# A change to a kernel

A Trainium2 kernel in raw Bass for eight cores. Each change is traced through the code before it is run; then its result is given, and at the end why.

## The inputs

From the reference program:

~~~python
kernel_name = 'mk_adj_preln_d4_adj_r2_ec4d1a'
~~~

The reference program's inputs, by name, type and shape, before any split over the cores:

~~~text
x: float32 [8, 1024, 128]
adj: int32 [8, 1024, 1024]
nodemask: float32 [8, 1024]
L0_gnn_weight: float32 [3, 128, 128]
L0_gnn_w_ih: float32 [384, 128]
L0_gnn_w_hh: float32 [384, 128]
L0_gnn_b_ih: float32 [384]
L0_gnn_b_hh: float32 [384]
L1_gnn_Wq: float32 [128, 128]
L1_gnn_Wk: float32 [128, 128]
L1_gnn_Wv: float32 [128, 128]
L1_gnn_Wo: float32 [128, 128]
L1_gnn_bo: float32 [128]
L2_gnn_W: float32 [128, 128]
L2_gnn_a: float32 [256, 1]
L3_gnn_W: float32 [128, 128]
L3_gnn_a: float32 [256, 1]
~~~

## The kernel

This version passes the check below. Parts that the changes do not touch are left out, as marked.

~~~python
from contextlib import ExitStack
from itertools import zip_longest
import concourse.bass as bass
from concourse import mybir
F32, BF16, F16, I32 = mybir.dt.float32, mybir.dt.bfloat16, mybir.dt.float16, mybir.dt.int32
ACT = mybir.ActivationFunctionType
ALU = mybir.AluOpType
P = 128
G, N, D = 8, 1024, 128
T = N // P
HALF = N // 2
TH = T // 2
LAYERS = 3
HEADS, HD = 8, 16
PAIRS = HEADS // 2
SLOT = 32
Q_BLOCKS = (0, 0, 1, 0, 2, 1)
K_BLOCKS = (0, 1, 0, 2, 0, 1)
ROWS = HD * len(Q_BLOCKS)
PARTS = 3
SLOPE = 0.2
EPS = 1e-5
NO_EDGE = -float(2 ** 100)
LOWEST = -3.0e38
LOW_F2 = -float(2 ** 70)
YBUFS, GBUFS = 8, 4
STEPS = 2 * T
RELUS_AHEAD = 4
TOP_AT = 5
NORM_FIRST = 3
WARM_START, WARM_QKV, WARM_SCORES, WARM_NORM, WARM_HALF, WARM_MAXIMA = 21, 14, 8, 20, 10, 9
WEXT = D + 3
PER_BANK = 3
STAGES = T
H_SCALE = float(2 ** 12)
PROBS = 16
OW = 132
GRU_COLS = {"ident": P, "wih_t": 3 * D, "w0_t": LAYERS * D, "whh_t": 3 * D, "bih": 3, "bhh": 3}
LATE_COLS = {"gat_wt": 2 * D, "gat_a": 4, "gat_arep": 4 * P, "wq": D, "wk": D, "wv": D, "wo": D, "wo_last": 2 * D,
             "bo": D, "slot_sum": P}
def columns_of(tile, widths):
    at = 0
    for width in widths.values():
        yield tile[:, at:at + width]
        at += width
def build(nc, x, adj, adj_t, nodemask, gru_pack, late_pack, gat_w, out):
    with ExitStack() as ctx:
        def sb(name, shape, dt=F32):
            return ctx.enter_context(nc.sbuf_tensor(name, shape, dt))
        def sem(name):
            return ctx.enter_context(nc.semaphore(name))
# ... lines 52 to 64 left out
        identb_s = sb("identb_s", [P, P], BF16)
        minus_s = sb("minus_s", [PARTS, P], BF16)
        alone_col = sb("alone_col", [P, T], BF16)
        alone_row = sb("alone_row", [1, N], BF16)
# ... lines 69 to 85 left out
        q_rows = sb("q_rows", [P, HEADS, N], BF16)
        k_rows = sb("k_rows", [P, HEADS, N], BF16)
        qp = sb("qp", [P, PARTS, N], BF16)
        kp = sb("kp", [P, PARTS, N], BF16)
        vp = sb("vp", [P, T, HEADS, SLOT])
        rowmax = sb("rowmax", [P, PAIRS, 2 * T])
        maxrest = sb("maxrest", [P, 2, 2 * T])
# ... lines 93 to 98 left out
        junk = h_parts[:, :, :].bitcast(BF16)
        wh = sb("wh", [P, T, OW])
        fcol = sb("fcol", [P, T, 3])
        mf2 = sb("mf2", [P, T]); gx = sb("gx", [P, T]); gm = sb("gm", [P, T])
        rinv = sb("rinv", [P, T])
        psum = ctx.enter_context(nc.psum_tensor("banks", [P, 8, HALF], F32))
        halves = (slice(0, HALF), slice(HALF, N))
        quarters = (slice(0, HALF // 2), slice(HALF // 2, HALF))
        def two_banks(k):
            return psum[:, k:k + 2, :].rearrange("p a b -> p (a b)")
        workn = work[:, :, :].rearrange("p (a b) n -> p a (b n)", b=2)
        h_hi, h_lo = (h_parts[:, p, :] for p in range(2))
        wfold_s = q_rows[:, 0:LAYERS, 0:2 * 3 * D].bitcast(F32)
        result = ctxn[:, 0:2, :].rearrange("p a n -> p (a n)")
        aggT, rT, zT, tT, nT, wT, zhT = (workn[:, k, :] for k in range(1, 8))
        hs = workn[:, 5, :]
        ctx_all = xn[:, :, :].rearrange("p t d -> p (t d)")
        f1row = qp[:, 0:2, :].rearrange("p a n -> p (a n)").bitcast(F32)
        gy, gp = work[:, 0:YBUFS, :], work[:, YBUFS:YBUFS + GBUFS, :]
        gup, gexp = work[:, 12:14, :], work[:, 14:16, :]
        bank_a, bank_b = ((0, 1), (2, 3)), ((2, 3), (0, 1))
        wh_banks = tuple((b[0], b[1], a[0]) for a, b in zip(bank_a, bank_b))
        WH_BANKS = len(wh_banks[0])
        f1_bank, f2_bank = (4, 7), (5, 6)
        last_sums, spread = 7, (4, 5, 6, 7)
        def score_bank(u):
            return (4, 7)[u % 2] if u < T else (4, 7, 5, 6)[u % 4]
        def sums(k, half):
            b = (bank_b, bank_a)[half][k][0]
            return psum[:, b:b + 2, 0:2 * OW].rearrange("p b (t c) -> p b t c", c=OW)
        gru_in, late_in = sem("gru_in"), sem("late_in")
        consts_ready, filled_s, folded, wfold_psum, wfold_ready = (
            sem(n) for n in ("consts_ready", "filled", "folded", "wfold_psum", "wfold_ready"))
        CONSTS, FILLS = 3, 7
        edge_ready, noedge_t_ready = sem("edge_ready"), sem("noedge_t_ready")
        x_in, stored = sem("x_in"), sem("stored")
        names = ("chain var_ready rstd_ready norm_ready turned hT_ready "
                 "hs_ready hnat_ready hi_ready lo_ready agg_ready aggT_ready hn_ready r_ready "
                 "n_ready z_ready rT_ready zT_ready wT_ready t_ready nT_ready h_ready back_ready "
                 "proj_ready part1_ready rest_ready part2_ready part3_ready rows0_in keys0_in rows_in maxpart_ready maxrow_ready rowmax_done "
                 "slot_ready slot_free v_psum v_ready score_ready prob_ready pv_done pair_saved "
                 "wh_psum wh_ready f2_ready f1_psum f1_ready fcol_saved alone_ready alone_psum alone_saved "
                 "small less_one top_ready top_psum toprow_ready gscore_ready relu_ready arg_ready gprob_ready "
                 "gpv_step gout_ready elu_out result_ready mask_in divided ctx_in rcp_ready spread_ready last_divided wo_ready gfold_ready").split()
        S = {n: sem(n) for n in names}
        stage_in = [sem(f"stage_in{k}") for k in range(STAGES)]
        stage_used = [sem(f"stage_used{k}") for k in range(STAGES)]
        max_in = [sem(f"max_in{hp}") for hp in range(PAIRS)]
        def row_uses(hp):
            return [("row", hp, t, a) for t in range(T) for a in range(2)] + [("max", hp)]
        pair_uses = []
        for hp in range(PAIRS):
            uses = row_uses(hp + 1) if hp + 1 < PAIRS else []
            pair_uses.append(uses + ([("sum", hp - 1)] if hp >= 1 else []))
        slot_order = row_uses(0) + sum(pair_uses, []) + [("sum", PAIRS - 1), ("wo",)]
        slot_at = {u: n for n, u in enumerate(slot_order)}
        def slot_bank(n):
            return 2 * (n % 4) if n < 2 * T else 2 * (n % 2)
        block = ctx.enter_context(nc.Block())
        gru_loads = [(gru_s[:], gru_pack)]
        late_loads = [(late_s[:], late_pack), (gw_s[:, :, 0:D], gat_w)]
        FIRST_PAIR, OTHER_PAIRS = slice(0, 2), slice(2, HEADS)
        def rows_of(eng, heads, keys, parts, landed):
            blocks, src, dst = ((Q_BLOCKS, qp, q_rows), (K_BLOCKS, kp, k_rows))[keys]
            for part in parts:
                eng.wait_ge(S[("part1_ready", "part2_ready", "part3_ready")[part]], 2 * (keys + 1))
                for n, p in enumerate(blocks):
                    if p == part:
                        eng.dma_start(dst[n * HD:(n + 1) * HD, heads, :], src[HD * heads.start:HD * heads.stop, part, :]
                                      ).then_inc(S[landed], 16)
        @block.sync
        def _(sp):
            sp.dma_start(xs[:, :, :], x).then_inc(x_in, 16)
            for dst, src in gru_loads:
                sp.dma_start(dst, src).then_inc(gru_in, 16)
            for n in range(2 * T):
                k, t = n % STAGES, n % T
                if n == T:
                    for dst, src in late_loads:
                        sp.dma_start(dst, src).then_inc(late_in, 16)
                if n >= STAGES:
                    sp.wait_ge(stage_used[k], 1)
                sp.dma_start(stage[:, k, :], (adj, adj_t)[n // T][t * P:(t + 1) * P, :]).then_inc(stage_in[k], 16)
            sp.dma_start(mask_s[:, :], nodemask).then_inc(S["mask_in"], 16)
            rows_of(sp, FIRST_PAIR, 0, range(PARTS), "rows0_in")
            rows_of(sp, FIRST_PAIR, 1, range(1, PARTS), "rows0_in")
            for keys in range(2):
                rows_of(sp, OTHER_PAIRS, keys, range(PARTS), "rows_in")
            def contexts(hp):
                sp.wait_ge(S["divided"], hp + 1)
                for j in range(4):
                    row = (2 * hp + j // 2) * HD
                    sp.dma_start(ctx_all[row:row + HD, halves[j % 2]], ctxn[SLOT * j:SLOT * j + HD, hp, :]).then_inc(S["ctx_in"], 16)
            for hp in range(PAIRS):
                sp.wait_ge(S["maxrow_ready"], hp + 1)
                for p in range(PARTS):
                    sp.dma_start(q_rows[ROWS + p:ROWS + p + 1, 2 * hp:2 * hp + 2, :],
                                 maxrow[p * 2 * T:(p + 1) * 2 * T, hp % 2, :]).then_inc(max_in[hp], 16)
                if hp >= 2:
                    contexts(hp - 2)
            contexts(PAIRS - 2)
            for h in range(2):
                sp.wait_ge(S["result_ready"], h + 1)
                sp.dma_start(out[:, h * TH:(h + 1) * TH, :],
                             result[:, halves[h]].rearrange("p (t d) -> p t d", t=TH)).then_inc(stored, 16)
            sp.wait_ge(stored, 2 * 16)
        @block.gpsimd
        def _(pool):
            norms = [0]
            def deviations(*hs):
                for h in hs:
                    c = slice(h * TH, (h + 1) * TH)
                    norms[0] += 1
                    pool.wait_ge(S["var_ready"], norms[0])
                    pool.tensor_tensor(rstd[:, c], var[:, c], minus_half[:, c], ALU.pow).then_inc(S["rstd_ready"], 1)
            pool.memset(qp[:, 0, 0:HALF], 1.0).then_inc(filled_s, 1)
            pool.memset(minus_half[:], -0.5).then_inc(filled_s, 1)
            pool.wait_ge(filled_s, 2)
            deviations(0, 1)
            filled = 2
            for dst, value in ((vp[:, :, :, :], 0.0), (vp[:, :, :, HD:HD + 1], 1.0),
                               (k_rows[ROWS:ROWS + SLOT, :, :], -1.0), (wh[:, :, D:OW], 1.0), (minus_s[:], -1.0)):
                pool.wait_ge(filled_s, filled)
                pool.memset(dst, value).then_inc(filled_s, 1)
                filled += 1
            for n in range(T, 2 * T):
                k, t = n % STAGES, n % T
                pool.wait_ge(stage_in[k], 16 * (n // STAGES + 1))
                pool.tensor_scalar(noedge_t[:, t, :], stage[:, k, :], 0.0, NO_EDGE, ALU.is_le, ALU.mult
                                   ).then_inc(noedge_t_ready, 1)
            deviations(0, 1)
            rows_of(pool, FIRST_PAIR, 1, (0,), "keys0_in")
            deviations(0, 1)
            for h in range(2):
                pool.wait_ge(S["norm_ready"], 2 * T + (h + 1) * TH)
                x_h = xs[:, h * TH:(h + 1) * TH, :]
                pool.tensor_scalar(x_h, x_h, 1.0, None, ALU.subtract).then_inc(S["less_one"], 1)
            deviations(0, 1)
        @block.vector
        def _(dve):
            v = nc.vector
            links = [0]
            def link(ins):
                links[0] += 1
                ins.then_inc(S["chain"], 1)
                dve.wait_ge(S["chain"], links[0])
            def chain():
                at = [0]
                def mark(ins):
                    links[0] += 1
                    ins.then_inc(S["chain"], 1)
                    at[0] = links[0]
                def before():
                    dve.wait_ge(S["chain"], at[0])
                return mark, before
            norms = [0]
            def normalise_steps(h, summed=False):
                ts = range(h * TH, (h + 1) * TH)
                c = slice(h * TH, (h + 1) * TH)
                mark, before = chain()
                if not summed:
                    for t in ts:
                        last = v.bn_stats(stats[:, t, :], xs[:, t, :])
                    mark(last)
                    yield
                    before()
                for t in ts:
                    last = v.bn_aggr(mv[:, t, :], stats[:, t, :])
                mark(last)
                yield
                before()
                v.tensor_scalar(var[:, c], mv[:, c, 1], EPS, None, ALU.add).then_inc(S["var_ready"], 1)
                norms[0] += 1
                n = norms[0]
                yield
                dve.wait_ge(S["rstd_ready"], n)
                for t in ts:
                    v.tensor_scalar(xn[:, t, :], xs[:, t, :], mv[:, t, 0:1], rstd[:, t:t + 1],
                                    ALU.subtract, ALU.mult).then_inc(S["norm_ready"], 1)
            def normalise(*hs, summed=False):
                for _ in zip_longest(*(normalise_steps(h, summed) for h in hs)):
                    pass
            def flat(tiles, h):
                return tiles[:, h * TH:(h + 1) * TH, :].rearrange("p t d -> p (t d)")
            dve.wait_ge(x_in, 16)
            normalise(0, 1)
            for h in range(2):
                dve.wait_ge(S["norm_ready"], TH * (h + 1))
                v.tensor_scalar(hs[:, halves[h]], flat(xn, h), 0.0, H_SCALE, ALU.max, ALU.mult).then_inc(S["hs_ready"], 1)
            dve.wait_ge(gru_in, 16 * len(gru_loads))
            v.tensor_copy(identb_s[:], ident_s[:]).then_inc(consts_ready, 1)
            v.tensor_tensor(brz_s[:], bih_s[:], bhh_s[:], ALU.add).then_inc(consts_ready, 1)
            dve.wait_ge(consts_ready, 2)
            v.tensor_scalar(nbz_s[:], brz_s[:, 1:2], -1.0, None, ALU.mult).then_inc(consts_ready, 1)
            for t in range(T):
                dve.wait_ge(stage_in[t], 16)
                v.tensor_scalar(edge01[:, t, :], stage[:, t, :], 0.0, None, ALU.not_equal).then_inc(edge_ready, 1)
                if t == 0:
                    for h in range(2):
                        dve.wait_ge(S["hi_ready"], h + 1)
                        v.tensor_tensor(h_lo[:, halves[h]], hs[:, halves[h]], h_hi[:, halves[h]], ALU.subtract
                                        ).then_inc(S["lo_ready"], 1)
            def no_edges(*ts):
                for t in ts:
                    v.tensor_scalar(noedge[:, t, :], stage[:, t, :], 0.0, NO_EDGE, ALU.is_le, ALU.mult
                                    ).then_inc(stage_used[t], 1)
            no_edges(*range(0, 4))
            for l in range(LAYERS):
                for h in range(2):
                    c = halves[h]
                    if l:
                        dve.wait_ge(S["hi_ready"], 2 * l + h + 1)
                        v.scalar_tensor_tensor(out=h_lo[:, c], in0=psum[:, h, :], scalar=H_SCALE, in1=h_hi[:, c],
                                               op0=ALU.mult, op1=ALU.subtract).then_inc(S["lo_ready"], 1)
                if l:
                    no_edges(*range(2 + 2 * l, 4 + 2 * l))
                for h in range(2):
                    c = halves[h]
                    dve.wait_ge(S["rT_ready"], 2 * l + h + 1)
                    dve.wait_ge(S["hn_ready"], 2 * l + h + 1)
                    link(v.scalar_tensor_tensor(out=tT[:, c], in0=psum[:, h, :], scalar=bhh_s[:, 2:3], in1=rT[:, c],
                                                op0=ALU.add, op1=ALU.mult))
                    dve.wait_ge(S["n_ready"], 2 * l + h + 1)
                    v.tensor_tensor(tT[:, c], psum[:, 2 + h, :], tT[:, c], ALU.add).then_inc(S["t_ready"], 1)
                    dve.wait_ge(S["zT_ready"], 2 * l + h + 1)
                    link(v.tensor_tensor(zhT[:, c], zT[:, c], hT[:, c], ALU.mult))
                    dve.wait_ge(S["nT_ready"], 2 * l + h + 1)
                    dve.wait_ge(S["wT_ready"], 2 * l + h + 1)
                    link(v.tensor_tensor(tT[:, c], nT[:, c], wT[:, c], ALU.mult))
                    v.tensor_tensor(hT[:, c], tT[:, c], zhT[:, c], ALU.add).then_inc(S["h_ready"], 1)
            for h in range(2):
                dve.wait_ge(S["back_ready"], h + 1)
                link(v.tensor_tensor(flat(xs, h), psum[:, h, :], flat(xs, h), ALU.add))
            normalise(0, 1)
            def rest_of(n):
                part, c, scale = (qp, kp)[n // 2], halves[n % 2], (HD ** -0.5, 1.0)[n // 2]
                dve.wait_ge(S["part1_ready"], n + 1)
                v.scalar_tensor_tensor(out=workn[:, n // 2, c], in0=psum[:, n, :], scalar=scale, in1=part[:, 0, c],
                                       op0=ALU.mult, op1=ALU.subtract).then_inc(S["rest_ready"], 1)
            def third_of(n):
                part, c = (qp, kp)[n // 2], halves[n % 2]
                dve.wait_ge(S["part2_ready"], n + 1)
                v.tensor_tensor(part[:, 2, c], workn[:, n // 2, c], part[:, 1, c], ALU.subtract).then_inc(S["part3_ready"], 1)
            for n in range(4):
                rest_of(n)
            for n in range(4):
# ... lines 345 to 374 left out
            def last_contexts():
# ... lines 376 to 378 left out
                link(v.reciprocal(rcp[:], psum[:, last_sums, 0:4 * TH]))
                v.tensor_copy(rl[:].rearrange("p (c r) -> p c r", r=SLOT), rcp[:, :, None].to_broadcast([P, 4 * TH, SLOT])
                              ).then_inc(S["rcp_ready"], 1)
                def divide(i):
                    c = slice(i * P, (i + 1) * P)
                    dve.wait_ge(S["spread_ready"], i + 1)
                    v.tensor_tensor(ctxn[:, hp, c], pvs[:, hp % 2, c], psum[:, spread[i], 0:P], ALU.mult).then_inc(S["last_divided"], 1)
                def add(i):
                    dve.wait_ge(S["wo_ready"], i + 1)
                    x_i = xs[:, i:T:TH, :]
                    link(v.tensor_tensor(x_i, psum[:, i, 0:2 * P].rearrange("p (h d) -> p h d", h=2), x_i, ALU.add))
                    for t in (i, i + TH):
                        last = v.bn_stats(stats[:, t, :], xs[:, t, :])
                    return last
# ... lines 393 to 397 left out
            def cut_maxima(hp):
                c = [maxpart[:, hp % 2, p * 2 * T:(p + 1) * 2 * T] for p in range(PARTS)]
                rest = maxrest[:, hp % 2, :]
                dve.wait_ge(S["slot_free"], slot_at[("row", hp, T - 1, 1)] + 1)
                link(v.tensor_copy(c[0], rowmax[:, hp, :]))
                link(v.tensor_tensor(rest, rowmax[:, hp, :], c[0], ALU.subtract))
                link(v.tensor_copy(c[1], rest))
                v.tensor_tensor(c[2], rest, c[1], ALU.subtract).then_inc(S["maxpart_ready"], 1)
            dve.wait_ge(noedge_t_ready, T)
            for use in slot_order[:-2]:
                if use[0] == "max":
                    cut_maxima(use[1])
                empty(use)
            dve.wait_ge(S["slot_free"], slot_at[("row", 0, T - 1, 1)] + 1)
            v.tensor_scalar(alone_col[:], rowmax[:, 0, 0:T], NO_EDGE / 2, NO_EDGE, ALU.is_lt, ALU.mult
                            ).then_inc(S["alone_ready"], 1)
            dve.wait_ge(late_in, 16 * len(late_loads))
            link(v.tensor_tensor(xs[:, :, :], xs[:, :, :], bo_s[:, None, :].to_broadcast([P, T, D]), ALU.add))
            last_contexts()
            normalise(0, 1, summed=True)
            for k in range(2):
                def row_maxima(t):
                    v.tensor_tensor_reduce(junk[:, t % 2, :], two_banks(f2_bank[0]), noedge[:, t, :], 1.0, LOW_F2,
                                           ALU.add, ALU.max, mf2[:, t:t + 1]).then_inc(S["rowmax_done"], 1)
                def maxima(half):
                    c = slice(half * TH, (half + 1) * TH)
                    part = [top_parts[:, c, p] for p in range(PARTS)]
                    dve.wait_ge(S["rowmax_done"], k * T + (half + 1) * TH)
                    dve.wait_ge(S["fcol_saved"], WH_BANKS * (k + 1))
                    v.tensor_scalar(gm[:, c], mf2[:, c], SLOPE, None, ALU.mult).then_inc(S["small"], 1)
                    link(v.scalar_tensor_tensor(out=gx[:, c], in0=mf2[:, c], scalar=1.0 - SLOPE, in1=fcol[:, c, 0],
                                                op0=ALU.mult, op1=ALU.add))
                    dve.wait_ge(S["small"], 2 * k + half + 1)
                    link(v.scalar_tensor_tensor(out=gx[:, c], in0=gx[:, c], scalar=0.0, in1=gm[:, c], op0=ALU.max, op1=ALU.add))
                    link(v.tensor_copy(part[0], gx[:, c]))
                    link(v.tensor_tensor(gx[:, c], gx[:, c], part[0], ALU.subtract))
                    link(v.tensor_copy(part[1], gx[:, c]))
                    v.tensor_tensor(part[2], gx[:, c], part[1], ALU.subtract).then_inc(S["top_ready"], 1)
                def exponent(u):
                    dve.wait_ge(S["gscore_ready"], k * STEPS + u + 1)
                    dve.wait_ge(S["relu_ready"], k * STEPS + u + 1)
                    y = gy[:, u % YBUFS, :]
                    v.scalar_tensor_tensor(out=y, in0=psum[:, score_bank(u), :], scalar=fcol[:, u % T, 2:3], in1=y,
                                           op0=ALU.add, op1=ALU.add).then_inc(S["arg_ready"], 1)
                def epilogue_steps(half):
                    c = slice(half * TH, (half + 1) * TH)
                    o = sums(k, half)
                    mark, before = chain()
                    dve.wait_ge(S["gpv_step"], k * STEPS + (half + 1) * T)
                    mark(v.reciprocal(rinv[:, c].rearrange("p (b t) -> p b t", b=2), o[:, :, :, D]))
                    yield
                    before()
                    if k == 0:
                        dve.wait_ge(S["mask_in"], 16)
                        mark(v.tensor_tensor(rinv[:, c], rinv[:, c], mask_s[:, c], ALU.mult))
                        yield
                        before()
                    for b in range(2):
                        last = v.tensor_tensor(gup[:, half, b * 2 * D:(b + 1) * 2 * D].rearrange("p (t d) -> p t d", t=2),
                                               o[:, b, :, 0:D], rinv[:, half * TH + 2 * b:half * TH + 2 * b + 2, None].to_broadcast([P, 2, D]),
                                               ALU.mult)
                    last.then_inc(S["gout_ready"], 1)
                    yield
                    dve.wait_ge(S["gout_ready"], 2 * k + half + 1)
                    x_h = flat(xs, half)
                    if k == 0:
                        dve.wait_ge(S["less_one"], half + 1)
                        mark(v.scalar_tensor_tensor(out=x_h, in0=gup[:, half, :], scalar=0.0, in1=x_h, op0=ALU.max, op1=ALU.add))
                        yield
                        before()
                        dve.wait_ge(S["elu_out"], half + 1)
                        mark(v.scalar_tensor_tensor(out=x_h, in0=gexp[:, half, :], scalar=1.0, in1=x_h, op0=ALU.min, op1=ALU.add))
                        yield
                        before()
                    else:
                        v.scalar_tensor_tensor(out=result[:, halves[half]], in0=gup[:, half, :], scalar=0.0, in1=x_h,
                                               op0=ALU.max, op1=ALU.add).then_inc(S["result_ready"], 1)
                dve.wait_ge(S["f2_ready"], 2 * (k + 1))
                for t in range(TH):
                    if t >= 2:
                        dve.wait_ge(S["rowmax_done"], k * T + t - 1)
                    row_maxima(t)
                maxima(0)
                for t in range(TH, TH + 1):
                    dve.wait_ge(S["rowmax_done"], k * T + t - 1)
                    row_maxima(t)
                first_half = epilogue_steps(0)
                for u in range(STEPS):
                    exponent(u)
                    if u in (0, 2, 3):
                        t = TH + 1 + (0, 2, 3).index(u)
                        dve.wait_ge(S["rowmax_done"], k * T + t - 1)
                        row_maxima(t)
                    elif u == 4:
                        maxima(1)
                    elif u == T + 4:
                        for _ in range(3 if k == 0 else 2):
                            next(first_half, None)
                    elif u in (T + 5, T + 6):
                        next(first_half, None)
                for _ in first_half:
                    pass
                next_norm = normalise_steps(0) if k == 0 else iter(())
                for _ in range(NORM_FIRST):
                    next(next_norm, None)
                for _ in zip_longest(next_norm, epilogue_steps(1)):
                    pass
                if k == 0:
                    normalise(1)
        @block.scalar
        def _(act):
            a = nc.scalar
            def turn_in(k, banks=(0, 1), hs=(0, 1)):
                for h in hs:
                    act.wait_ge(S["turned"], 2 * k + h + 1)
                    a.activation(hT[:, h * HALF:(h + 1) * HALF], psum[:, banks[h], :], ACT.Relu).then_inc(S["hT_ready"], 1)
            for h in range(2):
                act.wait_ge(S["hs_ready"], h + 1)
                a.copy(h_hi[:, halves[h]], hs[:, halves[h]]).then_inc(S["hi_ready"], 1)
            turn_in(0)
            act.wait_ge(wfold_psum, 1)
            for l in range(LAYERS):
                a.copy(wfold_s[:, l, :], psum[:, 4 + l, 0:3 * D]).then_inc(wfold_ready, 1)
            act.wait_ge(consts_ready, 3)
            act.wait_ge(filled_s, FILLS)
            for l in range(LAYERS):
                if l:
                    for h in range(2):
                        act.wait_ge(S["hnat_ready"], 2 * (l - 1) + h + 1)
                        a.activation(h_hi[:, halves[h]], psum[:, h, :], ACT.Copy, scale=H_SCALE).then_inc(S["hi_ready"], 1)
                for h in range(2):
                    c = halves[h]
                    act.wait_ge(S["agg_ready"], 2 * l + h + 1)
                    a.activation(aggT[:, c], psum[:, 2 + h, :], ACT.Copy, scale=1.0 / H_SCALE).then_inc(S["aggT_ready"], 1)
                    act.wait_ge(S["r_ready"], 2 * l + h + 1)
                    a.activation(rT[:, c], psum[:, 4 + h, :], ACT.Sigmoid, bias=brz_s[:, 0:1]).then_inc(S["rT_ready"], 1)
                    act.wait_ge(S["z_ready"], 2 * l + h + 1)
                    a.activation(zT[:, c], psum[:, 6 + h, :], ACT.Sigmoid, bias=brz_s[:, 1:2]).then_inc(S["zT_ready"], 1)
                    a.activation(wT[:, c], psum[:, 6 + h, :], ACT.Sigmoid, bias=nbz_s[:], scale=-1.0).then_inc(S["wT_ready"], 1)
                    act.wait_ge(S["t_ready"], 2 * l + h + 1)
                    a.activation(nT[:, c], tT[:, c], ACT.Tanh, bias=bih_s[:, 2:3]).then_inc(S["nT_ready"], 1)
            act.wait_ge(folded, 1)
            for k in range(2):
                a.activation(warep_s[:, k, 0, :], psum[:, 6 + k, 0:P], ACT.Copy, scale=1.0 - SLOPE).then_inc(S["gfold_ready"], 1)
                a.copy(warep_s[:, k, 1, :], psum[:, 6 + k, P:2 * P]).then_inc(S["gfold_ready"], 1)
                a.activation(gw_s[:, k, D:D + 2], psum[:, 6 + k, 2 * P:2 * P + 2], ACT.Copy, scale=1.0 - SLOPE
                             ).then_inc(S["gfold_ready"], 1)
                a.activation(gw_s[:, k, D + 2:D + 3], psum[:, 6 + k, 2 * P + 1:2 * P + 2], ACT.Copy, scale=SLOPE
                             ).then_inc(S["gfold_ready"], 1)
            turn_in(1)
            def first_of(n):
                act.wait_ge(S["proj_ready"], n + 1)
                a.activation((qp, kp)[n // 2][:, 0, halves[n % 2]], psum[:, n, :], ACT.Copy,
                             scale=(HD ** -0.5, 1.0)[n // 2]).then_inc(S["part1_ready"], 1)
            def second_of(n):
                act.wait_ge(S["rest_ready"], n + 1)
                a.copy((qp, kp)[n // 2][:, 1, halves[n % 2]], workn[:, n // 2, halves[n % 2]]).then_inc(S["part2_ready"], 1)
            for n in range(4):
                first_of(n)
            for n in range(4):
                second_of(n)
            act.wait_ge(S["v_psum"], 2)
            a.copy(vp[:, :, :, 0:HD], two_banks(4).rearrange("p (t h d) -> p t h d", t=T, h=HEADS)).then_inc(S["v_ready"], 1)
            act.wait_ge(noedge_t_ready, T)
            for hp in range(PAIRS):
                for u in range(4 * T):
                    n = 4 * T * hp + u
                    act.wait_ge(S["score_ready"], n + 1)
                    if n >= PROBS:
                        act.wait_ge(S["pv_done"], (n - PROBS) // 4 + 1)
                    a.activation(work[:, n % PROBS, :], psum[:, 4 + n % 3, :], ACT.Exp).then_inc(S["prob_ready"], 1)
                    if hp >= 1 and u == 3:
                        act.wait_ge(S["pv_done"], T * hp)
                        if hp >= 3:
                            act.wait_ge(S["slot_free"], slot_at[("sum", hp - 3)] + 1)
                        a.copy(pvs[:, (hp - 1) % 2, :], psum[:, 7, :]).then_inc(S["pair_saved"], 1)
            act.wait_ge(S["pv_done"], T * PAIRS)
            act.wait_ge(S["slot_free"], slot_at[("sum", PAIRS - 3)] + 1)
            a.copy(pvs[:, (PAIRS - 1) % 2, :], psum[:, 7, :]).then_inc(S["pair_saved"], 1)
            act.wait_ge(S["alone_psum"], 1)
            a.copy(alone_row[:], psum[0:1, 7, :].bitcast(BF16)).then_inc(S["alone_saved"], 1)
            for k in range(2):
                turn_in(2 + k, bank_a[k], (0, 1) if k == 0 else (1,))
                def projected(b):
                    tiles = slice(b * PER_BANK, min((b + 1) * PER_BANK, T))
                    n = tiles.stop - tiles.start
                    return tiles, psum[:, wh_banks[k][b], 0:n * WEXT].rearrange("p (t c) -> p t c", c=WEXT)
                def columns(b):
                    act.wait_ge(S["wh_psum"], WH_BANKS * k + b + 1)
                    tiles, o = projected(b)
                    a.copy(fcol[:, tiles, :], o[:, :, D:WEXT]).then_inc(S["fcol_saved"], 1)
                def states(b):
                    tiles, o = projected(b)
                    a.copy(wh[:, tiles, 0:D], o[:, :, 0:D]).then_inc(S["wh_ready"], 1)
                for h in range(2):
                    act.wait_ge(S["f1_psum"], 2 * k + h + 1)
                    a.copy(f1row[:, halves[h]], psum[:, f1_bank[h], :]).then_inc(S["f1_ready"], 1)
                def relu(u):
                    if u >= YBUFS:
                        act.wait_ge(S["gprob_ready"], k * STEPS + u - YBUFS + 1)
                    a.activation(gy[:, u % YBUFS, :], f1row[:, halves[u // T]], ACT.Relu, bias=fcol[:, u % T, 1:2]
                                 ).then_inc(S["relu_ready"], 1)
                def top_rows(half):
                    act.wait_ge(S["top_psum"], 2 * k + half + 1)
                    a.copy(top_row[:, halves[half]], psum[0:PARTS, bank_a[k][1], :].bitcast(BF16)[:, 0:HALF]
                           ).then_inc(S["toprow_ready"], 1)
                columns(0)
                act.wait_ge(S["f1_ready"], 2 * (k + 1))
                act.wait_ge(S["fcol_saved"], WH_BANKS * k + 1)
                for u in range(2):
                    relu(u)
                for b in range(1, WH_BANKS):
                    columns(b)
                for b in range(WH_BANKS):
                    states(b)
                act.wait_ge(S["fcol_saved"], WH_BANKS * (k + 1))
                for u in range(2, RELUS_AHEAD - 1):
                    relu(u)
                top_rows(0)
                relu(RELUS_AHEAD - 1)
                for u in range(STEPS):
                    act.wait_ge(S["arg_ready"], k * STEPS + u + 1)
                    if u >= GBUFS:
                        act.wait_ge(S["gpv_step"], k * STEPS + u - GBUFS + 1)
                    a.activation(gp[:, u % GBUFS, :], gy[:, u % YBUFS, :], ACT.Exp).then_inc(S["gprob_ready"], 1)
                    if u == TOP_AT:
                        top_rows(1)
                    if u + RELUS_AHEAD < STEPS:
                        relu(u + RELUS_AHEAD)
                    if k == 0 and u == T + 5:
                        act.wait_ge(S["gout_ready"], 1)
                        a.activation(gexp[:, 0, :], gup[:, 0, :], ACT.Exp).then_inc(S["elu_out"], 1)
                if k == 0:
                    turn_in(3, bank_a[1], (0,))
                    act.wait_ge(S["gout_ready"], 2)
                    a.activation(gexp[:, 1, :], gup[:, 1, :], ACT.Exp).then_inc(S["elu_out"], 1)
        @block.tensor
        def _(pe):
            mm = nc.tensor.matmul
            def keep_warm(n, bank, source=edge01[:, 0, :]):
                for _ in range(n):
                    mm(psum[:, bank, :], source[:, 0:P], source[:, 0:HALF], start=True, stop=True)
            def turn_out(k, banks=(0, 1), hs=(0, 1)):
                for h in hs:
                    for t in range(TH):
                        pe.wait_ge(S["norm_ready"], k * T + h * TH + t + 1)
                        last = nc.tensor.transpose(psum[:, banks[h], t * P:(t + 1) * P], xn[:, h * TH + t, :], ident_s[:])
                    last.then_inc(S["turned"], 1)
            pe.wait_ge(filled_s, 1)
            keep_warm(WARM_START, 2, qp[:, 0, :])
            pe.wait_ge(gru_in, 16 * len(gru_loads))
            for l in range(LAYERS):
                last = mm(psum[:, 4 + l, 0:3 * D], w0t_s[:, l, :], wih_s[:], start=True, stop=True)
            last.then_inc(wfold_psum, 1)
            turn_out(0)
            def tiles_of(h):
                return range(h * TH, (h + 1) * TH)
            def natural(l, h):
                pe.wait_ge(S["h_ready"], 2 * (l - 1) + h + 1)
                for t in range(TH):
                    last = nc.tensor.transpose(psum[:, h, t * P:(t + 1) * P],
                                               hT[:, (h * TH + t) * P:(h * TH + t + 1) * P], ident_s[:])
                return last
            def state_gates(h):
                for gate in range(2):
                    mm(psum[:, 4 + 2 * gate + h, :], whh_s[:, gate * D:(gate + 1) * D], hT[:, halves[h]], start=True, stop=False)
            def aggregate(l, sources, targets):
                for m, ready in ((h_hi, "hi_ready"), (h_lo, "lo_ready")):
                    for s in sources:
                        pe.wait_ge(S[ready], 2 * l + s // TH + 1)
                        if l == 0:
                            pe.wait_ge(edge_ready, s + 1)
                        for h in targets:
                            last = mm(psum[:, 2 + h, :], m[:, s * P:(s + 1) * P], edge01[:, s, halves[h]],
                                      start=(m is h_hi and s == 0), stop=(m is h_lo and s == T - 1))
                return last
            def input_gates(l, h):
                c = halves[h]
                pe.wait_ge(S["lo_ready"], 2 * l + h + 1)
                mm(psum[:, h, :], whh_s[:, 2 * D:3 * D], hT[:, c], start=True, stop=True).then_inc(S["hn_ready"], 1)
                pe.wait_ge(S["aggT_ready"], 2 * l + h + 1)
                mm(psum[:, 4 + h, :], wfold_s[:, l, 0:D], aggT[:, c], start=False, stop=True).then_inc(S["r_ready"], 1)
                mm(psum[:, 2 + h, :], wfold_s[:, l, 2 * D:3 * D], aggT[:, c], start=True, stop=True).then_inc(S["n_ready"], 1)
                mm(psum[:, 6 + h, :], wfold_s[:, l, D:2 * D], aggT[:, c], start=False, stop=True).then_inc(S["z_ready"], 1)
# ... lines 682 to 709 left out
            def slots_free(n):
                before = [m for m in range(n) if slot_bank(m) == slot_bank(n)]
                if before:
                    pe.wait_ge(S["slot_free"], before[-1] + 1)
            def fill(use):
# ... lines 715 to 717 left out
                if kind == "row":
                    _, hp, t, a = use
                    for h in range(2):
                        last = mm(psum[:, bank + h, :], q_rows[0:ROWS, 2 * hp + a, t * P:(t + 1) * P],
                                  k_rows[0:ROWS, 2 * hp + a, halves[h]], start=True, stop=True)
                elif kind == "max":
                    pe.wait_ge(S["maxpart_ready"], use[1] + 1)
# ... lines 725 to 730 left out
            def project():
                rows = (PAIRS - 1) * 2 * HD
                for use in slot_order[-2:]:
                    slots_free(slot_at[use])
                pe.wait_ge(S["ctx_in"], 16 * 4 * (PAIRS - 1))
                for t in range(T):
                    mm(psum[:, t % TH, t // TH * P:(t // TH + 1) * P], ctx_all[0:rows, t * P:(t + 1) * P], wo_s[0:rows, :],
                       start=(t < TH), stop=False, skip_group_check=True)
            def project_last():
                hp = PAIRS - 1
                pe.wait_ge(S["pair_saved"], PAIRS)
                for i in range(TH):
                    last = mm(psum[:, last_sums, 4 * i:4 * (i + 1)], pvs[:, hp % 2, i * P:(i + 1) * P], slotsum_s[:, 0:P:SLOT],
                              start=True, stop=True)
                last.then_inc(S["slot_ready"], 1)
# ... lines 746 to 755 left out
            def values():
                for h in range(2):
                    for t in range(TH):
                        last = mm(psum[:, 4 + h, t * P:(t + 1) * P], hT[:, (h * TH + t) * P:(h * TH + t + 1) * P],
                                  wv_s[:], start=True, stop=True)
                    last.then_inc(S["v_psum"], 1)
            def scores(hp, kt, js):
                for j in js:
                    n = 4 * (T * hp + kt) + j
                    if n >= 3:
                        pe.wait_ge(S["prob_ready"], n - 2)
                    mm(psum[:, 4 + n % 3, :], identb_s[:], noedge_t[:, kt, (j % 2) * HALF:(j % 2 + 1) * HALF],
                       start=True, stop=False)
                    mm(psum[:, 4 + n % 3, :], k_rows[0:ROWS + PARTS, 2 * hp + j // 2, kt * P:(kt + 1) * P],
                       q_rows[0:ROWS + PARTS, 2 * hp + j // 2, (j % 2) * HALF:(j % 2 + 1) * HALF],
                       start=False, stop=True).then_inc(S["score_ready"], 1)
            def context(hp, kt):
                n = T * hp + kt
                pe.wait_ge(S["prob_ready"], 4 * n + 4)
                if kt == 0 and hp >= 1:
                    pe.wait_ge(S["pair_saved"], hp)
                for j in range(4):
                    last = mm(psum[SLOT * j:SLOT * (j + 1), 7, :], vp[:, kt, 2 * hp + j // 2, :],
                              work[:, (4 * n + j) % PROBS, :], start=(kt == 0), stop=(kt == T - 1))
                last.then_inc(S["pv_done"], 1)
# ... lines 781 to 790 left out
            pe.wait_ge(consts_ready, CONSTS)
            pe.wait_ge(filled_s, FILLS)
            pe.wait_ge(S["rows0_in"], 16 * (len(Q_BLOCKS) + len(K_BLOCKS) - K_BLOCKS.count(0)))
            pe.wait_ge(S["keys0_in"], 16 * K_BLOCKS.count(0))
            for use in row_uses(0):
                fill(use)
            pe.wait_ge(S["rows_in"], 16 * (len(Q_BLOCKS) + len(K_BLOCKS)))
            pe.wait_ge(noedge_t_ready, T)
            for hp in range(PAIRS):
                rows = [u for u in pair_uses[hp] if u[0] == "row"]
                rest = [u for u in pair_uses[hp] if u[0] != "row"]
                def row():
                    if rows:
                        fill(rows.pop(0))
# ... lines 805 to 831 left out
            for k in range(2):
                a_banks = bank_a[k]
                def less_rows(bank, rows):
                    return mm(psum[:, bank, :], minus_s[0:rows.shape[0], :], rows, start=False, stop=True, skip_group_check=True)
                def columns_of(f, bank, h):
                    return mm(psum[:, bank, :], warep_s[:, k, f, :], hT[:, halves[h]], start=True, stop=(f == 1), skip_group_check=True)
                def f2_of(h):
                    pe.wait_ge(S["hT_ready"], 2 * (2 + k) + h + 1)
                    columns_of(1, f2_bank[h], h).then_inc(S["f2_ready"], 1)
                def f1_of(h):
                    pe.wait_ge(S["alone_saved"], 1)
                    columns_of(0, f1_bank[h], h)
                    less_rows(f1_bank[h], alone_row[:, halves[h]]).then_inc(S["f1_psum"], 1)
# ... lines 845 to 879 left out
                def top_rows(half):
                    pe.wait_ge(S["top_ready"], 2 * k + half + 1)
                    for i in range(TH):
                        last = nc.tensor.transpose(psum[0:PARTS, a_banks[1], :].bitcast(BF16)[:, i * P:(i + 1) * P],
                                                   top_parts[:, half * TH + i, :], identb_s[:])
                    last.then_inc(S["top_psum"], 1)
# ... lines 886 to 890 left out
                for u in range(STEPS):
# ... lines 892 to 901 left out
                    for i in range(TH):
                        last = mm(o[:, i // 2, i % 2, 0:D + 1], gp[:, u % GBUFS, i * P:(i + 1) * P], wh[:, t, 0:D + 1],
                                  start=(t == 0 and i % 2 == 0), stop=(t == T - 1), skip_group_check=True)
                    last.then_inc(S["gpv_step"], 1)
def kernel(x, adj, nodemask, L0_gnn_weight, L0_gnn_w_ih, L0_gnn_w_hh, L0_gnn_b_ih, L0_gnn_b_hh,
# ... lines 907 to 910 left out
    def by_row(w):
        heads = w.reshape(D, HEADS, HD).transpose(0, 2, 1)
        return np.concatenate([heads[:, :, :2].reshape(D, 2 * HD), heads[:, :, 2:].reshape(D, D - 2 * HD)], axis=1)
    def last_rows(w):
        o = np.zeros((2, 2, 2, SLOT, D), w.dtype)
        for b in range(2):
            o[b, :, b, :HD] = w.reshape(PAIRS, 2, HD, D)[PAIRS - 1]
        return o.reshape(2, P, D).transpose(1, 0, 2)
    f32 = np.float32
    row = np.arange(P)
    slot_sum = ((row[:, None] % SLOT == HD) & (row[:, None] // SLOT == row[None, :] // SLOT)).astype(f32)
    x, adj, nodemask = np.asarray(x), np.asarray(adj), np.asarray(nodemask)
    gat_a = [np.asarray(a).reshape(2, D) for a in (L2_gnn_a, L3_gnn_a)]
# ... lines 924 to 932 left out
    def side_by_side(parts, widths):
        return np.concatenate([parts[name].reshape(P, width) for name, width in widths.items()], axis=1)
# ... lines 935 to 943 left out
    for name, a in arrays.items():
        for core in range(G):
            feeds[core]["in_" + name] = np.ascontiguousarray(a[core] if name in per_graph else a)
        shape = feeds[0]["in_" + name].shape
        args.append(nc.dram_tensor("in_" + name, shape, mybir.dt.from_np(a.dtype), kind="ExternalInput").ap())
    out = nc.dram_tensor("out", (P, T, D), F32, kind="ExternalOutput").ap()
# ... lines 950 to 953 left out
~~~

## The check

Each version is built for the chip and then run in the instruction-level simulator with its race detector on. The run must end, and the outputs must be finite and agree with the reference within bounds. A version can fail by a data race, a semaphore race, a deadlock, NaN or inf, wrong values, a read of memory that it has not written, or a refusal by the build. The simulator fills memory that was never written with NaN and refuses most reads of bytes that still belong to an earlier tile. The race detector takes semaphore waits and drains, with what follows from them, as order. Queue order serves between TensorE's matmuls and transposes, except in the row-tile case below; on another engine it does not order a compute instruction's write after an earlier compute instruction's read, whatever the distance. It also counts as data races, when nothing orders them, two engines on one PSUM bank and 32-partition quadrant, reads included; two matmuls from different row tiles of one tiling mode into one bank and quadrant; and two Pool instructions in which different Q7 cores both read or both write the same 16 partitions, the cores being counted from each operand's start partition. A wait on an engine's compute instruction covers its earlier compute instructions. Most reads of SBUF or PSUM bytes last written under another tensor's name are refused, padding included.

## Change 1, to the kernel above

~~~diff
--- before.py
+++ after.py
@@ -213,19 +213,20 @@
                     pool.tensor_tensor(rstd[:, c], var[:, c], minus_half[:, c], ALU.pow).then_inc(S["rstd_ready"], 1)
             pool.memset(qp[:, 0, 0:HALF], 1.0).then_inc(filled_s, 1)
             pool.memset(minus_half[:], -0.5).then_inc(filled_s, 1)
-            pool.wait_ge(filled_s, 2)
+            pool.memset(vp[:, :, :, :], 0.0).then_inc(filled_s, 1)
+            pool.wait_ge(filled_s, 3)
+            pool.memset(vp[:, :, :, HD:HD + 1], 1.0).then_inc(filled_s, 1)
+            pool.memset(wh[:, :, D:OW], 1.0).then_inc(filled_s, 1)
+            pool.memset(minus_s[:], -1.0).then_inc(filled_s, 1)
             deviations(0, 1)
-            filled = 2
-            for dst, value in ((vp[:, :, :, :], 0.0), (vp[:, :, :, HD:HD + 1], 1.0),
-                               (k_rows[ROWS:ROWS + SLOT, :, :], -1.0), (wh[:, :, D:OW], 1.0), (minus_s[:], -1.0)):
-                pool.wait_ge(filled_s, filled)
-                pool.memset(dst, value).then_inc(filled_s, 1)
-                filled += 1
             for n in range(T, 2 * T):
                 k, t = n % STAGES, n % T
                 pool.wait_ge(stage_in[k], 16 * (n // STAGES + 1))
                 pool.tensor_scalar(noedge_t[:, t, :], stage[:, k, :], 0.0, NO_EDGE, ALU.is_le, ALU.mult
                                    ).then_inc(noedge_t_ready, 1)
+            pool.wait_ge(noedge_t_ready, T)
+            pool.memset(k_rows[ROWS:ROWS + SLOT, :, :], -1.0).then_inc(filled_s, 1)
+            pool.wait_ge(filled_s, FILLS)
             deviations(0, 1)
             rows_of(pool, FIRST_PAIR, 1, (0,), "keys0_in")
             deviations(0, 1)
@@ -519,7 +520,6 @@
             for l in range(LAYERS):
                 a.copy(wfold_s[:, l, :], psum[:, 4 + l, 0:3 * D]).then_inc(wfold_ready, 1)
             act.wait_ge(consts_ready, 3)
-            act.wait_ge(filled_s, FILLS)
             for l in range(LAYERS):
                 if l:
                     for h in range(2):
@@ -556,6 +556,7 @@
                 first_of(n)
             for n in range(4):
                 second_of(n)
+            act.wait_ge(filled_s, FILLS)
             act.wait_ge(S["v_psum"], 2)
             a.copy(vp[:, :, :, 0:HD], two_banks(4).rearrange("p (t h d) -> p t h d", t=T, h=HEADS)).then_inc(S["v_ready"], 1)
             act.wait_ge(noedge_t_ready, T)
~~~

### Trace

1. The diff, hunk by hunk.
 - Pool prologue: the `vp` zero memset moves ahead of the first wait, which becomes `filled_s` 3. The `vp` ones column, `wh[:, :, D:OW]` and `minus_s` memsets follow with no waits between them, then `deviations(0, 1)`. The loop with a wait before each memset goes.
 - Pool after the `noedge_t` loop: a wait on `noedge_t_ready` T, the `k_rows[ROWS:ROWS + SLOT]` memset, and a wait on `filled_s` FILLS.
 - ScalarE: `act.wait_ge(filled_s, FILLS)` leaves the place before the GRU layers.
 - ScalarE: the same wait reappears after the `second_of` calls, before the copy into `vp`.

2. Count of `filled_s`. In order: `qp` 1, `minus_half` 2, `vp` zero 3, `vp` ones 4, `wh` 5, `minus_s` 6, `k_rows` 7. `FILLS` is 7, so every `wait_ge(filled_s, FILLS)` can be met, and only by the last memset. All increments come from Pool, and the check's rule lets a wait on one instruction cover its earlier ones. `pe.wait_ge(filled_s, 1)` still names the `qp` memset, which stays first. Wait 3 names the `vp` zero memset. No wait has two possible sources.

3. Do the two `vp` memsets overlap unordered? `vp[:, :, :, :]` to 0.0 and then `vp[:, :, :, HD:HD + 1]` to 1.0 write the same bytes in column 16. The line between them, `pool.wait_ge(filled_s, 3)`, waits for the first one's completion. Ordered.

4. Does the first `deviations` see `minus_half`? `pool.tensor_tensor(rstd..., minus_half..., ALU.pow)` reads it. Its memset is increment 2 and the wait is for 3, so it has landed. `var` comes through `var_ready` 1 and 2, as the function itself waits. The three unwaited memsets in front of it touch `vp`, `wh` and `minus_s`, none of which it reads.

5. Q7 cores in the prologue. The Trainium skill's GPSIMD page says consecutive Pool instructions are not a barrier between cores, and the check counts cores from each operand's start partition. So which operands start elsewhere than partition 0? `qp`, `minus_half`, both `vp` memsets and `wh` cover 0 to 127 from 0. `minus_s` covers partitions 0 to 2 from 0, so core 0 alone writes there. `var`, `rstd`, `stage` and `noedge_t` are full-height too. In each of these, the same core meets the same 16 partitions. Removing the waits between them exposes no cross-core pair.

6. The `k_rows` memset is different. ROWS = 16 * 6 = 96, so it starts at partition 96 and spans 32. Counted from the start, core 0 has 96 to 111 and core 1 has 112 to 127, whereas a full-height write gives these to cores 6 and 7. Unordered neighbours would be a race.
 - Before it: the last `noedge_t` `tensor_scalar` writes all 128 partitions. `pool.wait_ge(noedge_t_ready, T)` needs 8 increments, n = 8 giving the first, n = 12 the fifth and n = 15 the eighth. That covers the last one and everything earlier on Pool, the `vp` ones, `wh` and `minus_s` memsets and the first `deviations` included.
 - After it: the next compute is `pow` into `rstd`, full height. `pool.wait_ge(filled_s, FILLS)` stands between and needs the memset's own increment.
 Both sides are closed by explicit waits, not by queue order.

7. Does the late `k_rows` memset create a cycle? It now needs all of `noedge_t`.
 - n = 8: Pool waits `stage_in[0]` at 32. Sync issues that load after `stage_used[0]`, from `no_edges(*range(0, 4))` before the layers.
 - n = 12: needs `stage_used[4]`, from `no_edges` at l = 1, range(4, 6).
 - n = 15: needs `stage_used[7]`, from l = 2, range(6, 8).
 VectorE at l = 2 waits `hi_ready` 5 and 6 from ScalarE. ScalarE used to wait FILLS before its layers; had that stayed, ScalarE would wait for Pool, Pool for VectorE and VectorE for ScalarE. The fourth hunk moves it past `second_of`, beyond all three layers.
 ScalarE's new wait then depends on Pool finishing `noedge_t`, whose last input is released near the start of VectorE's layer 2. Pool between these points waits only on `stage_in`, its own `noedge_t_ready` and `var_ready` 1 and 2. The printed PE waits on FILLS sit just before `row_uses(0)`, after the GRU. Lines 682 to 709 and 781 to 790 are left out and nothing is inferred from them. No cycle appears in the printed code.

8. Does Pool's new wait delay anything that the memset itself needs? The second `deviations(0, 1)` serves `normalise(0, 1)` after the GRU, with `var_ready` 3 and 4. VectorE produces these after `h_ready` of layer 2, with no need of `filled_s`. Pool reaches `pow` after its waits, then `rows_of` for keys part 0. No loop.

9. What else hung on ScalarE's removed early wait? Its writes up to the new place are `hT`, `h_hi`, `aggT`, `rT`, `zT`, `wT`, `nT`, `warep_s`, `gw_s`, `qp`/`kp` and the `wfold_s` copies. Of these only `qp` meets a Pool fill: `first_of(0)` writes `qp[:, 0, 0:HALF]`, memset to 1.0. Is the write ordered after the memset? PE did `pe.wait_ge(filled_s, 1)` first, and ScalarE waits `wfold_psum`, incremented by a later PE matmul. So memset, PE wait, PE increment, ScalarE wait form a chain. The same chain covers PE's `keep_warm` reads of `qp`, since a wait on a PE instruction covers its earlier ones.

10. `vp` on ScalarE. `a.copy(vp[:, :, :, 0:HD], ...)` overwrites zeros from increment 3; the moved `act.wait_ge(filled_s, FILLS)` is directly above `v_psum` and this copy. Column 16 is not in `0:HD`, so the ones stay. PE's `context` reads full 32-wide slots, all filled, and PE itself waits FILLS before the row fills.

11. `wh` and `minus_s`. ScalarE's `states` writes `0:D`, disjoint from `D:OW`. PE reads `wh[:, t, 0:D + 1]` and `minus_s` long after its own FILLS wait. Values and written state are unchanged.

12. `k_rows` at its later time. The row DMAs write partitions 0 to 95, `dst[n * HD:(n + 1) * HD]` with n up to 5; the memset writes 96 to 127. They share no bytes. `fill` for "row" reads `k_rows[0:ROWS]`; `scores` reads `0:ROWS + PARTS`, partitions 0 to 98. Both follow `pe.wait_ge(filled_s, FILLS)`, so -1.0 is present and no unwritten byte is read. `wfold_s` is a view of `q_rows`, not `k_rows`, so the printed views put nothing live under the late memset.

13. Legality: each memset keeps its operand, dtype and engine; start 96 with 32 partitions is the operand used before. No allocation changes.

14. Weighing. The riskiest new access is the off-zero `k_rows` memset among full-height Pool work, closed by `pool.wait_ge(noedge_t_ready, T)` before and `pool.wait_ge(filled_s, FILLS)` after. The deadlock it could have caused is closed by moving ScalarE's FILLS wait past the GRU. The residue is an unseen line that needs FILLS early. The forecast is a pass.

Verdict before the run: it passes the check (chance of passing: 92 in 100).

### Result

The version passed the check. It also gave the right result on a Trainium2 chip.

## Why change 1 passed

A near version failed with a data race:

~~~text
RaceCondition: Serialization hazard (Pool instruction with Q7 core 6 writing SBUF partitions 96-111 then Pool instruction with Q7 core 0 writing SBUF partitions 96-111): the earlier instruction is Pool instruction #21 and engine Pool is only synchronized with Pool instructions through #13 when the current instruction issues; two Q7 cores both reading, or both writing, the same 16 SBUF partitions at the same time can corrupt data and hang the Pool engine (seen on trn2 hardware). Make the Pool engine wait for the earlier instruction's completion before it issues the current one.
Earlier instruction:
[cut]
~~~

From that version to this one:

~~~diff
--- before.py
+++ after.py
@@ -225,5 +225,7 @@
                 pool.tensor_scalar(noedge_t[:, t, :], stage[:, k, :], 0.0, NO_EDGE, ALU.is_le, ALU.mult
                                    ).then_inc(noedge_t_ready, 1)
+            pool.wait_ge(noedge_t_ready, T)
             pool.memset(k_rows[ROWS:ROWS + SLOT, :, :], -1.0).then_inc(filled_s, 1)
+            pool.wait_ge(filled_s, FILLS)
             deviations(0, 1)
             rows_of(pool, FIRST_PAIR, 1, (0,), "keys0_in")
~~~

The weak point is `pool.memset(k_rows[ROWS:ROWS + SLOT, :, :], -1.0)`. ROWS is 16 * 6 = 96, so the operand starts at partition 96. Counted from there, core 0 writes 96-111, while in a full-height instruction core 6 does. The message gives the deciding rule: two Q7 cores writing the same 16 partitions need the earlier instruction's completion awaited. The GPSIMD page agrees that consecutive Pool instructions are no barrier.

The near version differs only in lacking the waits on either side. Its message has core 6 and then core 0 writing 96-111, with Pool synchronised only through #13 when #21 mattered. The memset is the only printed Pool compute instruction whose operand starts off partition 0, so it is the later one; the earlier is likely the last `noedge_t` `tensor_scalar`. Here `pool.wait_ge(noedge_t_ready, T)` needs all eight increments. `pool.wait_ge(filled_s, FILLS)` then holds the next full-height `pow`; a version lacking that wait alone was not run.

In the kernel before the change, `pool.wait_ge(filled_s, filled)` before each memset of the loop kept both sides ordered. With the late memset, ScalarE's FILLS wait also cannot stay before the GRU layers; here it is moved past them, and leaving it early was not run.

The trace in hindsight. The forecast was right. Step 6 decided it: it found the start at partition 96, the core 0 against core 6 overlap, and the wait on each side; the near run confirms the side before the memset. What step 7 calls the fourth hunk is the third of the three that the diff prints. The pass settles the doubt left in steps 7 and 14 about an unseen line needing FILLS early: none stopped the run. Step 7 inferred nothing from the left-out lines, and its cycle with an unmoved ScalarE wait was not run. The separate chip result was right too.

To carry over. When a Pool instruction whose operand starts off partition 0 is moved among full-height Pool instructions, check for a completion wait on both its sides, and that every engine awaiting its semaphore can still reach what the moved instruction now depends on.
